# Regrouping the Vector engine's work on the last unit of the edge pass: end sums, total, residual, statistics and variance

A Trainium2 kernel in raw Bass, reviewed for correctness before it was run.

## The reference

~~~python
import numpy as np
import jax
import jax.numpy as jnp
def _softmax(x, axis=-1):
    return jax.nn.softmax(x, axis=axis)
def _gelu(x):
    return jax.nn.gelu(x, approximate=True)
def _silu(x):
    return jax.nn.silu(x)
def _sigmoid(x):
    return jax.nn.sigmoid(x)
def _layernorm(x, axis=-1, eps=1e-05):
    m = jnp.mean(x, axis=axis, keepdims=True)
    v = jnp.var(x, axis=axis, keepdims=True)
    return (x - m) / jnp.sqrt(v + eps)
def _scatter_add(tgt, idx, src, axis=0):
    return tgt.at[idx].add(src)
def _segment_sum(src, seg, n):
    return jax.ops.segment_sum(src, seg, n)
kernel_name = 'mk_adj_resnorm_d4_adj_r2_e7beaf'
def setup_inputs(seed: int=0):
    np.random.seed(seed)
    _w = jnp.asarray
    def _rec_inputs():
        import jax
        import jax.numpy as jnp
        _gk = jax.random.key(seed)
        x = -0.0005207 + 1.001 * jax.random.normal(jax.random.fold_in(_gk, 1), (64, 128, 128), jnp.float32)
        _a = jax.random.bernoulli(jax.random.fold_in(_gk, 2), 0.015625, (64, 128, 128))
        _a = jnp.logical_or(_a, jnp.swapaxes(_a, -1, -2))
        _a = jnp.logical_or(_a, jnp.eye(128, dtype=bool))
        _af = _a.astype(jnp.float32)
        adj = _af
        _nm = jnp.ones((64, 128), dtype=bool)
        nodemask = _nm
        return (x, adj, nodemask)
    x, adj, nodemask = _rec_inputs()
    def _L0_gnn_setup():
        import jax, jax.numpy as jnp
        import numpy as np
        B, N, F, H = (16, 512, 128, 128)
        key = jax.random.key(seed)
        k1, k2, k3, k4, k5 = jax.random.split(key, 5)
        x = jax.random.normal(k1, (B, N, F), dtype=jnp.float32)
        adjacency = (jax.random.uniform(k2, (B, N, N)) < 0.05).astype(jnp.float32)
        node_mask = jax.random.uniform(k3, (B, N)) < 0.9
        W1 = jax.random.normal(k4, (F, H), dtype=jnp.float32) / np.sqrt(F)
        b1 = jnp.zeros((H,), dtype=jnp.float32)
        W2 = jax.random.normal(k5, (H, F), dtype=jnp.float32) / np.sqrt(H)
        b2 = jnp.zeros((F,), dtype=jnp.float32)
        eps = jnp.zeros((1,), dtype=jnp.float32)
        return {'x': x, 'adjacency': adjacency, 'node_mask': node_mask, 'W1': W1, 'b1': b1, 'W2': W2, 'b2': b2, 'eps': eps}
    _L0_gnn_all = _L0_gnn_setup()
    _L0_gnn_in = {k: v for k, v in _L0_gnn_all.items() if k in ('W1', 'b1', 'W2', 'b2', 'eps')}
    del _L0_gnn_all
    def _L1_gnn_setup():
        import jax, jax.numpy as jnp
        import numpy as np
        key = jax.random.key(seed)
        k1, k2, k3, k4 = jax.random.split(key, 4)
        B, N, D = (8, 1024, 128)
        embeddings = jax.random.normal(k1, (B, N, D), dtype=jnp.float32)
        adjacency_matrix = jax.random.uniform(k2, (B, N, N), dtype=jnp.float32)
        cost_matrix = jax.random.uniform(k3, (B, N, N), dtype=jnp.float32)
        W = jax.random.normal(k4, (D, 2 * D), dtype=jnp.float32) * (1.0 / np.sqrt(2 * D))
        b = jnp.zeros((D,), dtype=jnp.float32)
        return {'embeddings': embeddings, 'adjacency_matrix': adjacency_matrix, 'cost_matrix': cost_matrix, 'W': W, 'b': b}
    _L1_gnn_all = _L1_gnn_setup()
    _L1_gnn_in = {k: v for k, v in _L1_gnn_all.items() if k in ('W', 'b')}
    del _L1_gnn_all
    def _L2_gnn_setup():
        import jax, jax.numpy as jnp
        import numpy as np
        def _normalize_adjacency(adj):
            N = adj.shape[-1]
            adj_self = adj + jnp.eye(N, dtype=adj.dtype)
            rowsum = adj_self.sum(axis=2)
            d_inv_sqrt = rowsum ** (-0.5)
            d_inv_sqrt = jnp.where(jnp.isinf(d_inv_sqrt), 0.0, d_inv_sqrt)
            return adj_self * d_inv_sqrt[:, :, None] * d_inv_sqrt[:, None, :]
        key = jax.random.key(seed)
        k1, k2, k3 = jax.random.split(key, 3)
        B, N, Fin, Fout = (32, 512, 128, 128)
        x = jax.random.normal(k1, (B, N, Fin), dtype=jnp.float32)
        adj = jax.random.uniform(k2, (B, N, N), dtype=jnp.float32)
        limit = float(np.sqrt(6.0 / (Fin + Fout)))
        weight = jax.random.uniform(k3, (Fin, Fout), dtype=jnp.float32, minval=-limit, maxval=limit)
        bias = jnp.zeros((Fout,), dtype=jnp.float32)
        return {'x': x, 'adj': adj, 'weight': weight, 'bias': bias}
    _L2_gnn_all = _L2_gnn_setup()
    _L2_gnn_in = {k: v for k, v in _L2_gnn_all.items() if k in ('weight', 'bias')}
    del _L2_gnn_all
    def _L3_gnn_setup():
        import jax, jax.numpy as jnp
        import numpy as np
        B, S, H, HID = (1, 512, 128, 128)
        LN_EPS = 1e-05
        def _layernorm(y, gamma, beta):
            mu = jnp.mean(y, axis=-1, keepdims=True)
            var = jnp.mean(jnp.square(y - mu), axis=-1, keepdims=True)
            return (y - mu) * jax.lax.rsqrt(var + LN_EPS) * gamma + beta
        key = jax.random.key(seed)
        ks = jax.random.split(key, 8)
        x = jax.random.normal(ks[0], (B, S, H), dtype=jnp.float32)
        adj = jax.random.uniform(ks[1], (B, S, S), dtype=jnp.float32)
        W1 = jax.random.normal(ks[2], (2 * H, HID), dtype=jnp.float32) / np.sqrt(2 * H)
        b1 = jnp.zeros((HID,), dtype=jnp.float32)
        W2 = jax.random.normal(ks[3], (HID, HID), dtype=jnp.float32) / np.sqrt(HID)
        b2 = jnp.zeros((HID,), dtype=jnp.float32)
        gamma = jnp.ones((HID,), dtype=jnp.float32)
        beta = jnp.zeros((HID,), dtype=jnp.float32)
        return {'x': x, 'adj': adj, 'W1': W1, 'b1': b1, 'W2': W2, 'b2': b2, 'gamma': gamma, 'beta': beta}
    _L3_gnn_all = _L3_gnn_setup()
    _L3_gnn_in = {k: v for k, v in _L3_gnn_all.items() if k in ('W1', 'b1', 'W2', 'b2', 'gamma', 'beta')}
    del _L3_gnn_all
    return {'x': x, 'adj': adj, 'nodemask': nodemask, 'L0_gnn_W1': _L0_gnn_in['W1'], 'L0_gnn_b1': _L0_gnn_in['b1'], 'L0_gnn_W2': _L0_gnn_in['W2'], 'L0_gnn_b2': _L0_gnn_in['b2'], 'L0_gnn_eps': _L0_gnn_in['eps'], 'L1_gnn_W': _L1_gnn_in['W'], 'L1_gnn_b': _L1_gnn_in['b'], 'L2_gnn_weight': _L2_gnn_in['weight'], 'L2_gnn_bias': _L2_gnn_in['bias'], 'L3_gnn_W1': _L3_gnn_in['W1'], 'L3_gnn_b1': _L3_gnn_in['b1'], 'L3_gnn_W2': _L3_gnn_in['W2'], 'L3_gnn_b2': _L3_gnn_in['b2'], 'L3_gnn_gamma': _L3_gnn_in['gamma'], 'L3_gnn_beta': _L3_gnn_in['beta']}
def reference(x, adj, nodemask, L0_gnn_W1, L0_gnn_b1, L0_gnn_W2, L0_gnn_b2, L0_gnn_eps, L1_gnn_W, L1_gnn_b, L2_gnn_weight, L2_gnn_bias, L3_gnn_W1, L3_gnn_b1, L3_gnn_W2, L3_gnn_b2, L3_gnn_gamma, L3_gnn_beta):
    import jax
    import jax.numpy as jnp
    def _L0_gnn_ref(x, adjacency, node_mask, W1, b1, W2, b2, eps):
        import jax, jax.numpy as jnp
        import numpy as np
        B, N, F, H = (16, 512, 128, 128)
        x_agg = jnp.einsum('bnf,bnm->bmf', x, adjacency)
        h = (1.0 + eps) * x + x_agg
        y = jnp.maximum(h @ W1 + b1, 0.0) @ W2 + b2
        return jnp.where(node_mask[..., None], y, jnp.zeros((), dtype=y.dtype))
    def _L1_gnn_ref(embeddings, adjacency_matrix, cost_matrix, W, b):
        import jax, jax.numpy as jnp
        import numpy as np
        degree = adjacency_matrix.sum(axis=-1)[:, :, None]
        sum_neighbors = jnp.einsum('bid,bij->bjd', embeddings, cost_matrix) / degree
        concatenated = jnp.concatenate([embeddings, sum_neighbors], axis=-1)
        out = jnp.einsum('bnk,dk->bnd', concatenated, W) + b
        return jax.nn.relu(out)
    def _L2_gnn_ref(x, adj, weight, bias):
        import jax, jax.numpy as jnp
        import numpy as np
        def _normalize_adjacency(adj):
            N = adj.shape[-1]
            adj_self = adj + jnp.eye(N, dtype=adj.dtype)
            rowsum = adj_self.sum(axis=2)
            d_inv_sqrt = rowsum ** (-0.5)
            d_inv_sqrt = jnp.where(jnp.isinf(d_inv_sqrt), 0.0, d_inv_sqrt)
            return adj_self * d_inv_sqrt[:, :, None] * d_inv_sqrt[:, None, :]
        adj_norm = _normalize_adjacency(adj)
        support = jnp.einsum('bni,io->bno', x, weight)
        out = jnp.einsum('bnm,bmo->bno', adj_norm, support) + bias
        return out
    def _L3_gnn_ref(x, adj, W1, b1, W2, b2, gamma, beta):
        import jax, jax.numpy as jnp
        import numpy as np
        B, S, H, HID = (1, 512, 128, 128)
        LN_EPS = 1e-05
        def _layernorm(y, gamma, beta):
            mu = jnp.mean(y, axis=-1, keepdims=True)
            var = jnp.mean(jnp.square(y - mu), axis=-1, keepdims=True)
            return (y - mu) * jax.lax.rsqrt(var + LN_EPS) * gamma + beta
        hi = jnp.einsum('bsh,hk->bsk', x, W1[:H])
        hj = jnp.einsum('bsh,hk->bsk', x, W1[H:])
        h = jax.nn.relu(hi[:, :, None, :] + hj[:, None, :, :] + b1)
        y = jnp.einsum('bijk,kl->bijl', h, W2) + b2
        y = _layernorm(y, gamma, beta)
        out = jnp.einsum('bij,bijh->bih', adj, y)
        return out
    x = _layernorm(x + _L0_gnn_ref(x, adj, nodemask, L0_gnn_W1, L0_gnn_b1, L0_gnn_W2, L0_gnn_b2, L0_gnn_eps), axis=-1)
    x = _layernorm(x + _L1_gnn_ref(x, adj, adj, L1_gnn_W, L1_gnn_b), axis=-1)
    x = _layernorm(x + _L2_gnn_ref(x, adj, L2_gnn_weight, L2_gnn_bias), axis=-1)
    x = _layernorm(x + _L3_gnn_ref(x, adj, L3_gnn_W1, L3_gnn_b1, L3_gnn_W2, L3_gnn_b2, L3_gnn_gamma, L3_gnn_beta), axis=-1)
    return x
_drawn_inputs = setup_inputs
def setup_inputs(seed=0):
    import zlib
    import numpy as np
    out = dict(_drawn_inputs(seed))
    spreads = {'L0_gnn_b1': (0.0, 0.1),
     'L0_gnn_b2': (0.0, 0.1),
     'L1_gnn_b': (0.0, 0.1),
     'L2_gnn_bias': (0.0, 0.1),
     'L3_gnn_b1': (0.0, 0.1),
     'L3_gnn_b2': (0.0, 0.1),
     'L3_gnn_gamma': (1.0, 0.2),
     'L3_gnn_beta': (0.0, 0.1)}
    factors = {}
    for name, (base, spread) in spreads.items():
        noise = np.random.default_rng([zlib.crc32(name.encode()), seed]).standard_normal(out[name].shape)
        drawn = base * np.exp(spread * noise) if base else spread * noise
        out[name] = jnp.asarray(drawn.astype(out[name].dtype))
    for name, factor in factors.items():
        out[name] = (out[name] * factor).astype(out[name].dtype)
    return out
~~~

## The kernel before

This version passed the check below.

Parts that the change does not touch are left out, as marked.

~~~python
import concourse.bass as bass
from concourse import mybir
from contextlib import ExitStack
from functools import partial
P = 128
B = 64
GROUP = 2
GROUPS = B // GROUP
SLOTS = 4
ROUNDS = GROUPS // SLOTS
PERIOD = 24.2
APART = PERIOD / SLOTS
AGES1 = 4
UNITS = GROUPS
PERIOD3 = 16.6
GW = GROUP * P
ELL = 4
CSR = 2
SLOT_W = ELL * P
CSR_W = CSR * P
CAPACITY = CSR_W
CH = 384
TILES = CH // P
ALL_CHUNKS = -(-P * P // CH)
LN_EPS = 1e-5
FRONT = ["L0_W1", "L0_W2", "L0_b2"]
BACK = ["L1_WaT", "L1_WbT", "L2_W", "L3_W1a", "L3_W1b", "L3_W2", "L1_b", "L2_b", "L3_b2", "gamma", "beta"]
COLS = ["L0_b1", "L0_eps", "L3_b1"]
FRONT_W = len(FRONT) * P + len(COLS)
BACK_W = len(BACK) * P
def gnn_stack(nc, x_d, a_d, at_d, mask_d, diag_d, front_d, back_d, a_g, at_g, out_d):
# ... lines 32 to 34 left out
    ALU = mybir.AluOpType
    ACT = mybir.ActivationFunctionType
    AX = mybir.AxisListType
    hh_s = nc.dram_tensor("hh_scratch", (GROUPS, P, GROUP * 2 * P), f32).ap()
    res_s = nc.dram_tensor("res_scratch", (GROUPS, P, GW), f32).ap()
    ot_s = nc.dram_tensor("ot_scratch", (GROUPS, P, GW), bf16).ap()
    ctx = ExitStack()
    with ctx:
        def sb(name, shape, dt=f32):
            return ctx.enter_context(nc.sbuf_tensor(name, shape, dt))
        def sem(name):
            return ctx.enter_context(nc.semaphore(name))
        front = sb("front", [P, FRONT_W])
        back = sb("back", [P, BACK_W])
        C = {n: front[:, i * P:(i + 1) * P] for i, n in enumerate(FRONT)}
# ... lines 50 to 90 left out
        X, AT = slots("X"), slots("AT")
        A = slots("A")
        A0 = slots("A0_")
        AD = slots("AD")
# ... lines 95 to 131 left out
        TE = [sb(f"TE{q}", [P, GROUP, ELL - 1, P], f32r) for q in K2]
# ... lines 133 to 135 left out
        S = [sb(f"S{q}", [P, GROUP, CSR_W], f32r) for q in K2]
        T = [sb(f"T{q}", [P, GROUP, CSR_W], f32r) for q in K2]
        ST = [sb(f"ST{q}", [P, GROUP * CSR, P]) for q in K2]
# ... lines 139 to 151 left out
        accE = [sb(f"accE{q}", [P, GROUP, P]) for q in K2]
        tot = [sb(f"tot{q}", [P, GROUP, P]) for q in K2]
        tout = [sb(f"tout{q}", [P, GROUP, P]) for q in K2]
        ostats = [sb(f"ostats{q}", [P, GROUP, 6]) for q in K2]
# ... lines 156 to 164 left out
        bank = [ctx.enter_context(nc.psum_tensor(f"bank{n}", [P, 512], f32)) for n in range(8)]
# ... lines 166 to 177 left out
        COUNTS = GROUP * (P + 1)
# ... lines 179 to 208 left out
        assum, aesd, aerstd = ssum[0][:, 0:TILES], esd[0][:, 0:TILES], erstd[0][:, 0:TILES]
        aosb, agout, atout, ay4 = accE[0][:, 0, :], tot[0][:, 0, :], tout[0][:, 0, :], y4[0][:, 0, :]
        aA, aAT, rest, nz = (hC[:, i * P:(i + 1) * P] for i in range(4))
        rank, pos32, acc, goff = sqC[:, 0, :], sqC[:, 1, :], sqC[:, 2, :], orstd[1][:, 0:1]
# ... lines 213 to 260 left out
        def after(engine, name, n):
            engine.wait_ge(a[name], UNITS + n)
        SLOT_STORED = ROUNDS * 2 * 16 + 1
        def staggered(stages, r, counts, ages):
            times = [(at + APART * k, i, k) for i, (at, _) in enumerate(stages) for k in K4]
            for at, i, k in sorted((at % PERIOD, i, k) for at, i, k in times):
                age = int((stages[i][0] + APART * k) // PERIOD)
                assert age < AGES1
                if age in ages:
# ... lines 270 to 272 left out
        def is_last(r):
            return isinstance(r, int) and r == ROUNDS - 1
        def rounds(engine, stages, between={}, counted=()):
            def all_counts(r):
# ... lines 277 to 287 left out
        def wait_past(engine, semaphore, n):
            if not isinstance(n, int) or n > 0:
                engine.wait_ge(semaphore, n)
        T3 = {"idx": 0, "T": 2.44, "spu": 3.82, "hs": 6.51, "beg": 7.08, "Qp": 7.27, "rows": 8.02, "spl": 8.21, "kS": 11.23, "V": 11.89,
              "g0": 12.34, "T2": 14.04, "r0": 14.78, "cols": 15.16, "gc": 15.34, "kST": 15.55, "g1": 15.81, "rc": 16.63, "r1": 17.9,
              "m0": 18.3, "mc": 19.24, "s0": 19.26, "m1": 19.31, "sqc": 20.27, "d0": 20.97, "s1": 21.21, "dc": 21.5, "d1": 23.51,
              "std": 23.58, "rec": 24.31, "w": 25.33, "x0": 25.58, "yn": 25.84, "x1": 25.92, "a1": 28.54, "a2": 29.78, "sc": 31.11,
              "tot": 33.56, "gm": 33.91, "rs": 34.76, "st": 35.78, "ag": 37.68, "fstd": 38.76, "frec": 41.49, "om": 43.47, "sh": 46.57,
              "app": 49.01}
        AGES = 4
        START3, EARLY, CATCH, COUNTED = 216.0, 5.0, 25.0, 217.0
        def at_end(u):
            return isinstance(u, int) and u == UNITS - 1
        def flow(stages, p, counts, ages):
            times = [(at + PERIOD3 / 2 * q, i, q) for i, (at, _) in enumerate(stages) for q in K2]
            for at, i, q in sorted((at % PERIOD3, i, q) for at, i, q in times):
                age = int((stages[i][0] + PERIOD3 / 2 * q) // PERIOD3)
                assert age < AGES
                if age in ages:
                    stages[i][1](q, 2 * (p - age) + q, lambda d=0: counts(q - 2 * age - d))
        def passage(dense, edges, once=()):
            plan = [(at, 0, i, 0, stage) for i, (at, stage) in enumerate(once)]
            for i, (at, stage) in enumerate(dense):
                for k in K4:
                    for r in range(ROUNDS):
                        if r + int((at + APART * k) // PERIOD) >= ROUNDS - 1:
                            plan.append((PERIOD * r + at + APART * k, 1, i, k, partial(stage, k, r, SLOTS * r + k + 1)))
            for i, (at, stage) in enumerate(edges):
                for q in K2:
                    for p in range(AGES):
                        if p + int((at + PERIOD3 / 2 * q) // PERIOD3) < AGES:
                            u = 2 * p + q
                            then = PERIOD3 / 2 * u + at
                            plan.append((START3 + then - EARLY * max(0.0, 1 - then / CATCH), 2, i, u, partial(stage, q, u, partial(lambda u, d=0: u + 1 - d, u))))
            for _, _, _, _, call in sorted(plan, key=lambda x: x[:4]):
                call()
        def units(engine, stages, counted=()):
            last = UNITS // 2 - 1
            def constant(p):
                return lambda d: 2 * p + 1 + d
            with engine.Fori(AGES, last) as p:
                counts = {d: engine.snap(2 * p + 1 + d) for d in range(-2 * AGES, 2)}
# ... lines 330 to 340 left out
        def _(sp):
# ... lines 342 to 347 left out
            def next_x(k, r, n):
                if not is_last(r):
                    sp.wait_ge(s["t0_done"], n)
                    load(X[k][:, :, :], x_d, SLOTS * (r + 1) + k, x_loaded[k])
            def next_at(k, r, n):
                if not is_last(r):
                    sp.wait_ge(s["sums_psum"], n)
                    sp.wait_ge(s["ai_done"], n)
# ... lines 356 to 358 left out
            def next_a(k, r, n):
                if not is_last(r):
                    sp.wait_ge(s["xT_psum"], n)
                    load(A[k][:, :, :], a_d, SLOTS * (r + 1) + k, a_loaded[k])
# ... lines 363 to 383 left out
            def next_ot(q, u, count):
                if not isinstance(u, int) or u < UNITS - 2:
                    sp.wait_ge(b["QT_psum"], count())
                    load_ot(u + 2, q)
            def next_h(q, u, count):
                if not isinstance(u, int) or u < UNITS - 2:
                    sp.wait_ge(b["split_done"], count())
                    sp.wait_ge(b["hs_ready"], count())
                    load_h(u + 2, q)
            def next_res(q, u, count):
                if not isinstance(u, int) or u < UNITS - 2:
                    sp.wait_ge(b["tout_ready"], count())
                    load_res(u + 2, q)
# ... lines 397 to 399 left out
            dense_stages = [(24.2, next_a), (25.28, next_x), (25.66, next_at), (26.27, keep(ot, ot_s, "ot_ready", ot_stored)),
                     (58.51, keep(res, res_s, "res_ready", stored)), (69.62, keep(hh, hh_s, "hh_ready", stored))]
            edge_stages = [(T3["idx"] + 0.5, next_ot), (max(T3["spl"], T3["hs"]) + 1.5, next_h), (T3["rs"] + 0.8, next_res), (T3["app"] + 1.0, store)]
            rounds(sp, dense_stages)
            passage(dense_stages, edge_stages, once=[(ROUNDS // 2 * PERIOD + PERIOD * 3, first_units)])
# ... lines 405 to 410 left out
            with sp.If(fullest > CAPACITY):
                for q in K2:
                    sp.wait_ge(out_stored[q], UNITS // 2 * 16 + 1)
                def load_adj(g):
                    sp.dma_start(aA[:, :], a_g[bass.ds(g, 1), :, :].rearrange("o p c -> p (o c)")).then_inc(a["A_loaded"], 16)
# ... lines 416 to 429 left out
            for q in K2:
                sp.wait_ge(out_stored[q], UNITS // 2 * 16 + 1)
        @block.gpsimd
        def _(pool):
# ... lines 434 to 504 left out
            def add_bias2(k, r, n):
                if isinstance(r, int) and r == 0:
                    pool.wait_ge(s_center, 1)
                pool.wait_ge(s["x2_ready"], n)
# ... lines 509 to 526 left out
            def add_halves(q, u, count):
                if at_end(u):
                    return
                pool.wait_ge(b["ymE0_ready"], count())
                pool.wait_ge(b["ymE1_ready"], count())
                nc.gpsimd.tensor_tensor(half[:, :, :, :], ym[q][:, :, 0:2, :], ym[q][:, :, 2:4, :], ALU.add).then_inc(b["half_done"], 1)
            def add_pairs(q, u, count):
                if at_end(u):
                    return
                pool.wait_ge(b["half_done"], count())
                wait_past(pool, b["tot_ready"], count(2))
                nc.gpsimd.tensor_tensor(accE[q][:, :, :], half[:, :, 0, :], half[:, :, 1, :], ALU.add).then_inc(b["accE_ready"], 1)
            def times_gamma(q, u, count):
                if at_end(u):
                    return
                pool.wait_ge(b["tot_ready"], count())
                nc.gpsimd.tensor_tensor(tot[q][:, :, :], tot[q][:, :, :], spread_rows(C["gamma"]), ALU.mult).then_inc(b["gout_done"], 1)
            def add_residual(q, u, count):
                if at_end(u):
                    return
                pool.wait_ge(gres_loaded[q], (u - q) * 8 + 16)
                pool.wait_ge(b["gout_done"], count())
                wait_past(pool, b["out_ready"], count(2))
                nc.gpsimd.tensor_tensor(tout[q][:, :, :], tot[q][:, :, :], gRES[q][:, :, :], ALU.add).then_inc(b["tout_ready"], 1)
            def weights(q, u, count):
                if at_end(u):
                    return
                if isinstance(u, int) and u == 0:
                    pool.wait_ge(most_done, 1)
                pool.wait_ge(b["erstd_ready"], count())
# ... lines 557 to 569 left out
            dense_stages = [(3.9, add_scaled), (20.34, add_identity), (20.37, mark_edges), (26.78, find_holes), (28.51, keep_counts), (33.57, negate_mean),
                     (34.21, make_shift), (34.26, guard_root), (35.9, scale_adj), (37.09, add_bias2), (48.2, residual)]
            edge_stages = [(T3["spl"], split_lower), (T3["hs"], add_ends), (T3["a1"], add_halves), (T3["a2"], add_pairs), (T3["gm"], times_gamma),
                      (T3["rs"], add_residual), (T3["w"], weights), (T3["om"], out_mean), (T3["sh"], out_shift)]
            rounds(pool, dense_stages, between={0: index_constants}, counted=(1,))
            passage(dense_stages, edge_stages)
# ... lines 576 to 598 left out
        def _(act):
# ... lines 600 to 658 left out
            def keep_Q(q, u, count):
                if isinstance(u, int) and u == 0:
                    act.wait_ge(off_ready, 1)
                act.wait_ge(b["TE_ready"], count())
# ... lines 663 to 704 left out
            def apply_out(q, u, count):
                if at_end(u):
                    return
                act.wait_ge(b["oshift_ready"], count())
# ... lines 709 to 713 left out
            dense_stages = [(6.13, keep_hT), (9.59, relu_u), (18.14, ln_std(0)), (22.88, keep_xT), (25.51, keep_sums), (26.81, keep_p), (29.16, root_rowsum),
                     (32.43, ln_std(1)), (34.71, apply1), (37.63, keep_gT), (44.5, ln_std(2)), (46.32, apply2), (51.26, keep_x3T),
                     (54.46, keep_hh)]
            edge_stages = [(T3["spu"], split_upper), (T3["Qp"], keep_Q), (T3["kS"], keep_S), (T3["kST"], keep_ST), (T3["r0"], hidden_ell(0)),
                      (T3["r1"], hidden_ell(1)), (T3["rc"], hidden_csr), (T3["s0"], square_ell(0)), (T3["s1"], square_ell(1)),
                      (T3["sqc"], square_csr), (T3["std"], spread), (T3["fstd"], out_std), (T3["app"], apply_out)]
            rounds(act, dense_stages, between={0: identities})
            passage(dense_stages, edge_stages)
# ... lines 722 to 746 left out
        def _(dve):
# ... lines 748 to 854 left out
                                                          xb[k][:, g, :], ALU.mult, ALU.add)
                last.then_inc(s["t2_done"], 1)
            stats0, var0, rstd0, apply0 = layer_norm(0)
            stats1, var1, rstd1, _ = layer_norm(1)
            stats2, var2, rstd2, _ = layer_norm(2)
            def cast_counts():
                dve.wait_ge(s["found_ready"], GROUPS)
                dve.wait_ge(s["unlike_done"], GROUPS)
                nc.vector.tensor_copy(flaw[:, B:B + GROUPS], flawed[:, :])
                nc.vector.tensor_scalar(cnt[:, :].rearrange("p (u g) -> p u g", g=GROUP), found[:, :, :], float(ELL), 0.0,
                                        ALU.subtract, ALU.max).then_inc(cnt_ready, 1)
                nc.vector.tensor_tensor(fits[:, :, 0:GROUP * ELL].rearrange("p u (g d) -> p u g d", g=GROUP),
                                        place[:, :].unsqueeze(1).unsqueeze(1).to_broadcast([P, GROUPS, GROUP, ELL]),
                                        found[:, :, :].unsqueeze(3).to_broadcast([P, GROUPS, GROUP, ELL]), ALU.is_lt)
            def fullest_graph():
                dve.wait_ge(count_psum, 1)
                nc.vector.tensor_copy(off[:, :], off_ps)
                nc.vector.tensor_scalar(off2[:, :], off_ps, 2.0, None, ALU.mult).then_inc(off_ready, 1)
                nc.vector.tensor_tensor(fits[:, :, GROUP * ELL:ROWS3].rearrange("p u (g c) -> p u g c", g=GROUP),
                                        listed[:, :].unsqueeze(1).unsqueeze(1).to_broadcast([P, GROUPS, GROUP, CSR]),
                                        graph_ps.rearrange("p (u g) -> p u g", g=GROUP).unsqueeze(3).to_broadcast([P, GROUPS, GROUP, CSR]), ALU.is_lt)
                nc.vector.tensor_reduce(most[0:1, 0:1], graph_ps[0:1, :], AX.X, ALU.max)
                nc.vector.tensor_reduce(most[0:1, 1:2], flaw_ps[0:1, :], AX.X, ALU.max).then_inc(most_done, 1)
                dve.wait_ge(most_done, 1)
                nc.vector.scalar_tensor_tensor(most[0:1, 0:1], most[0:1, 1:2], float(P * P), most[0:1, 0:1], ALU.mult, ALU.add).then_inc(most_done, 1)
                dve.wait_ge(most_done, 2)
                nc.vector.tensor_scalar(most_i[0:1, :], most[0:1, 0:1], float(P * P), 0.0, ALU.min, ALU.max).then_inc(most_ready, 1)
            def spread_last(ap, width=P):
                return ap.unsqueeze(2).to_broadcast([P, ap.shape[1], width])
            def begin(q, u, count):
                if isinstance(u, int) and u == 0:
                    dve.wait_ge(off_ready, 1)
                wait_past(dve, b["ST_psum"], count(2))
                for g in K2:
                    last = nc.vector.tensor_scalar(begun[q][:, g, :], edge[:, 0:CSR_W], off[:, bass.ds(u * GROUP + g, 1)], None, ALU.is_ge)
                last.then_inc(b["begun_ready"], 1)
            def slot_edges(q, u, count):
                dve.wait_ge(b["QT_psum"], count())
                wait_past(dve, b["HE1_psum"], count(2))
                nc.vector.tensor_tensor(TE[q][:, :, :, :], QT_ps.unsqueeze(2).to_broadcast([P, GROUP, ELL - 1, P]),
                                        odd[:, :, :].unsqueeze(1).to_broadcast([P, GROUP, ELL - 1, P]), ALU.is_equal).then_inc(b["TE_ready"], 1)
            def list_edges(q, u, count):
                dve.wait_ge(b["V_psum"], count())
                wait_past(dve, b["HC_psum"], count(2))
                nc.vector.tensor_tensor(T[q][:, :, :], SV_ps, edge7[:, :].unsqueeze(1).to_broadcast([P, GROUP, CSR_W]),
                                        ALU.is_equal).then_inc(b["T_ready"], 1)
            def sums_ell(g):
                def stage(q, u, count):
                    dve.wait_ge(b[f"sqE{g}_ready"], count())
                    wait_past(dve, b["esd_ready"], count(2))
                    nc.vector.tensor_reduce(ssum[q][:, g * ELL:(g + 1) * ELL], sqE[g][:, :, :], AX.X, ALU.add).then_inc(b[f"ssE{g}_ready"], 1)
                return stage
            def sums_csr(q, u, count):
                dve.wait_ge(b["sqC_ready"], count())
                wait_past(dve, b["esd_ready"], count(2))
                nc.vector.tensor_reduce(ssum[q][:, 2 * ELL:ROWS3], sqC[:, :, :], AX.X, ALU.add).then_inc(b["ssC_ready"], 1)
            def invert(q, u, count):
                dve.wait_ge(b["esd_ready"], count())
                wait_past(dve, b["wE_ready"], count(2))
                nc.vector.reciprocal(erstd[q][:, :], esd[q][:, :]).then_inc(b["erstd_ready"], 1)
                if at_end(u):
                    dve.wait_ge(b["erstd_ready"], count())
                    wait_past(dve, b["yC_ready"], count(2))
                    dve.wait_ge(b["wE_ready"], count(1))
                    nc.vector.tensor_tensor(wE[q][:, :], erstd[q][:, :], fits[:, u, :], ALU.mult).then_inc(b["wE_ready"], 1)
            def weigh_ell(g):
                def stage(q, u, count):
                    dve.wait_ge(b["wE_ready"], count())
                    wait_past(dve, b["half_done"], count(2))
                    nc.vector.tensor_tensor(ym[q][:, g, :, :], YE_ps[g], spread_last(wE[q][:, g * ELL:(g + 1) * ELL]), ALU.mult).then_inc(b[f"ymE{g}_ready"], 1)
                return stage
            def weigh_csr(q, u, count):
                dve.wait_ge(b["wE_ready"], count())
                wait_past(dve, b["O_psum"], count(2))
                nc.vector.tensor_tensor(yC[q][:, :, :], YC_ps, spread_last(wE[q][:, 2 * ELL:ROWS3]), ALU.mult).then_inc(b["yC_ready"], 1)
            def last_ends(q, u, count):
                dve.wait_ge(b["ymE0_ready"], count())
                dve.wait_ge(b["ymE1_ready"], count())
                dve.wait_ge(b["accE_ready"], count(1))
                nc.vector.tensor_tensor(half[:, :, :, :], ym[q][:, :, 0:2, :], ym[q][:, :, 2:4, :], ALU.add).then_inc(b["half_done"], 1)
                dve.wait_ge(b["half_done"], count())
                nc.vector.tensor_tensor(accE[q][:, :, :], half[:, :, 0, :], half[:, :, 1, :], ALU.add).then_inc(b["accE_ready"], 1)
            def last_sums(q, u, count):
                dve.wait_ge(b["tot_ready"], count())
                dve.wait_ge(b["tout_ready"], count(1))
                nc.vector.tensor_tensor(tot[q][:, :, :], tot[q][:, :, :], C["gamma"].unsqueeze(1).to_broadcast([P, GROUP, P]), ALU.mult).then_inc(b["gout_done"], 1)
                dve.wait_ge(b["gout_done"], count())
                dve.wait_ge(gres_loaded[q], (u - q) * 8 + 16)
                dve.wait_ge(b["out_ready"], count(2))
                nc.vector.tensor_tensor(tout[q][:, :, :], tot[q][:, :, :], gRES[q][:, :, :], ALU.add).then_inc(b["tout_ready"], 1)
            def total(q, u, count):
                if at_end(u):
                    last_ends(q, u, count)
                dve.wait_ge(b["O_psum"], count())
                dve.wait_ge(b["accE_ready"], count())
                wait_past(dve, b["tout_ready"], count(2))
                nc.vector.tensor_tensor(tot[q][:, :, :], O_ps, accE[q][:, :, :], ALU.add).then_inc(b["tot_ready"], 1)
                if at_end(u):
                    last_sums(q, u, count)
            def out_stats(q, u, count):
                dve.wait_ge(b["tout_ready"], count())
                for g in K2:
                    last = nc.vector.bn_stats(ostats[q][:, g, :], tout[q][:, g, :])
                last.then_inc(b["ostats_done"], 1)
            def out_var(q, u, count):
                dve.wait_ge(s_const, 16)
                dve.wait_ge(b["ostats_done"], count())
                wait_past(dve, b["ostd_ready"], count(2))
                wait_past(dve, b["omean_ready"], count(2))
                for g in K2:
                    last = nc.vector.bn_aggr(omv[q][:, g, :], ostats[q][:, g, :])
                last.then_inc(b["omv_ready"], 1)
            def out_rstd(q, u, count):
                dve.wait_ge(b["ostd_ready"], count())
                wait_past(dve, b["out_ready"], count(2))
                nc.vector.reciprocal(orstd[q][:, :], ostd[q][:, :]).then_inc(b["orstd_done"], 1)
                if at_end(u):
                    dve.wait_ge(b["orstd_done"], count())
                    dve.wait_ge(out_stored[q], (u - q) * 8 + 1)
                    dve.wait_ge(b["out_ready"], count(1))
                    for g in K2:
                        last = nc.vector.tensor_scalar(y4[q][:, g, :], tout[q][:, g, :], omv[q][:, g, 0:1], orstd[q][:, g:g + 1], ALU.subtract, ALU.mult)
                    last.then_inc(b["out_ready"], 1)
            dense_stages = [(5.48, find_flaws), (14.94, sum0), (15.62, stats0), (16.57, var0), (19.4, rstd0), (20.43, apply0), (26.49, degrees), (27.21, sum1a),
                     (28.48, sum1b), (30.57, stats1), (31.6, inverse_root), (31.93, var1), (32.89, rstd1), (39.51, sum2),
                     (41.27, stats2), (42.85, var2), (44.78, rstd2)]
            edge_stages = [(T3["beg"], begin), (T3["T"], slot_edges), (T3["T2"], list_edges), (T3["d0"], sums_ell(0)), (T3["d1"], sums_ell(1)), (T3["dc"], sums_csr),
                      (T3["rec"], invert), (T3["x0"], weigh_ell(0)), (T3["x1"], weigh_ell(1)), (T3["yn"], weigh_csr),
                      (T3["tot"], total), (T3["st"], out_stats), (T3["ag"], out_var), (T3["frec"], out_rstd)]
            rounds(dve, dense_stages, between={1: center_layer3, 2: split_layer3, 3: edge_tables}, counted=(1, 2, 3))
            passage(dense_stages, edge_stages, once=[(COUNTED, cast_counts), (COUNTED + 1.2, fullest_graph)])
            units(dve, edge_stages, counted=range(-8, 1))
            dve.wait_ge(most_ready, 1)
            fullest = dve.value_load(most_i[0:1, 0:1], min_val=0, max_val=P * P)
            with dve.If(fullest > CAPACITY):
                nc.vector.tensor_scalar(edge1[:, :], edge[:, :], 1.0, None, ALU.add)
                def mark(n):
                    after(dve, "A_loaded", 16 * n)
                    nc.vector.tensor_scalar(nz[:, :], aA[:, :], 0.0, None, ALU.not_equal).then_inc(a["nz_done"], 1)
                    after(dve, "nz_done", n)
                with dve.Fori(0, B) as g:
                    mark(g + 1)
                    nc.vector.tensor_reduce(cntf[:, bass.ds(g, 1)], nz[:, :], AX.X, ALU.add).then_inc(a["counted"], 1)
                after(dve, "counted", B)
                nc.vector.tensor_copy(cnt[:, :], cntf[:, :]).then_inc(a["cnt_ready"], 1)
                after(dve, "off_psum", 1)
                nc.vector.tensor_copy(off[:, :], aoff_ps).then_inc(a["off_ready"], 1)
                after(dve, "off_ready", 1)
                def graph(p, h, g):
                    mark(g + (B + 1))
                    nc.vector.tensor_copy(goff[:, :], off[:, bass.ds(g, 1)])
                    nc.vector.memset(acc[:, :], 0.0)
                    nc.vector.tensor_tensor_scan(rank[:, :], nz[:, :], zeros[:, :], 0.0, ALU.add, ALU.add).then_inc(a["rank_done"], 1)
                    after(dve, "rank_done", g + 1)
                    nc.vector.scalar_tensor_tensor(pos32[:, :], rank[:, :], goff[:, 0:1], nz[:, :], ALU.add, ALU.mult).then_inc(a["shifted"], 1)
                    with dve.Fori(0, ALL_CHUNKS) as c:
                        n = g * ALL_CHUNKS + c + 1
                        after(dve, "shifted", n + g)
                        nc.vector.tensor_copy(apos, pos32[:, :]).then_inc(a["pos_ready"], 1)
                        nc.vector.tensor_scalar(abegun, edge[:, :], goff[:, 0:1], None, ALU.is_ge).then_inc(a["begun_ready"], 1)
                        after(dve, "V_psum", n)
                        nc.vector.tensor_tensor(aT, aV_ps, edge1[:, :], ALU.is_equal).then_inc(a["T_ready"], 1)
                        after(dve, "T_ready", n)
                        nc.vector.tensor_copy(aT16[:, :], aT.bitcast(f32)).then_inc(a["T16_ready"], 1)
                        after(dve, "M_psum", n)
                        after(dve, "ST_ready", n)
                        nc.vector.tensor_tensor(aWS, aM_ps, aST, ALU.mult).then_inc(a["WS_ready"], 1)
                        after(dve, "sq_ready", n)
                        nc.vector.tensor_reduce(assum, asq, AX.X, ALU.add).then_inc(a["ssum_ready"], 1)
                        after(dve, "sd_ready", n)
                        nc.vector.reciprocal(aerstd, aesd).then_inc(a["rstd_done"], 1)
                        after(dve, "begun_ready", n)
                        nc.vector.tensor_scalar(pos32[:, :], pos32[:, :], float(CH), None, ALU.subtract)
                        nc.vector.tensor_scalar(goff[:, :], goff[:, :], float(CH), None, ALU.subtract).then_inc(a["shifted"], 1)
                        after(dve, "O_psum", n)
                        nc.vector.tensor_tensor(acc[:, :], acc[:, :], aO_ps, ALU.add).then_inc(a["acc_done"], 1)
                        after(dve, "acc_done", n)
                    nc.vector.tensor_copy(aosb, acc[:, :]).then_inc(a["O_ready"], 1)
                    after(dve, "t_done", g + 1)
                    nc.vector.bn_stats(ostats[0][:, 0, :], atout).then_inc(a["stats_done"], 1)
                    dve.wait_ge(s_const, 16)
                    after(dve, "stats_done", g + 1)
                    nc.vector.bn_aggr(omv[0][:, 0, :], ostats[0][:, 0, :]).then_inc(a["var_ready"], 1)
                    after(dve, "ostd_ready", g + 1)
                    nc.vector.reciprocal(orstd[0][:, 0:1], ostd[0][:, 0:1]).then_inc(a["orstd_done"], 1)
                    after(dve, "orstd_done", g + 1)
                    dve.wait_ge(a["stored"], 16 * g + 1)
                    nc.vector.tensor_scalar(ay4, atout, omv[0][:, 0, 0:1], orstd[0][:, 0:1], ALU.subtract, ALU.mult).then_inc(a["out_ready"], 1)
                every_graph(dve, graph)
        @block.tensor
        def _(pe):
            pe.wait_ge(s_front, 16)
            pe.wait_ge(s_setp, 2)
            def products(out, lhs, rhs, done, bias=None):
                if bias is not None:
                    nc.tensor.matmul(out, ones_b[:, :], bias[:, :, :], start=True, stop=False)
                for g in range(GROUP):
                    last = nc.tensor.matmul(out[:, g, :], lhs(g), rhs(g), start=bias is None,
                                            stop=bias is None or g == GROUP - 1)
                last.then_inc(s[done], 1)
            l3_w = back[:, P * BACK.index("L3_W1a"):P * (BACK.index("L3_W1a") + 2)]
            def hidden0(k, r, n):
                pe.wait_ge(s["a0_ready"], n)
                pe.wait_ge(x_loaded[k], 16 * r + 16)
                wait_past(pe, s["rT_ready"], n - 1)
                products(hT_ps, lambda g: X[k][:, g, :], lambda g: A0[k][:, g, :], "hT_psum")
            def mlp0a(k, r, n):
                pe.wait_ge(s["hT_ready"], n)
# ... lines 1063 to 1069 left out
            def mlp0b(k, r, n):
                if isinstance(r, int) and r == 0:
                    pe.wait_ge(s_bias, 1)
                wait_past(pe, s["t0_done"], n - 1)
                pe.wait_ge(s["rT_ready"], n)
                products(y_ps, lambda g: rT[k][:, g, :], lambda g: C["L0_W2"], "y_psum", bias=bias0)
            def turn1(k, r, n):
                pe.wait_ge(s["x1_ready"], n)
# ... lines 1078 to 1082 left out
            def project1(k, r, n):
                if isinstance(r, int) and r == 0:
                    pe.wait_ge(s_const, 16)
                    pe.wait_ge(s_bias, 2)
                pe.wait_ge(s["xT_ready"], n)
                wait_past(pe, s["p_ready"], n - 1)
                wait_past(pe, s["z_done"], n - 1)
                products(p_ps, lambda g: xT[k][:, g, 0:P], lambda g: C["L1_WaT"], "p_psum", bias=bias1)
                products(q_ps, lambda g: xT[k][:, g, P:2 * P], lambda g: C["L1_WbT"], "q_psum")
            def aggregate2(k, r, n):
                pe.wait_ge(s["ad_ready"], n)
                pe.wait_ge(s["x2_ready"], n)
                wait_past(pe, s["t2_done"], n - 1)
                products(gT_ps, lambda g: xn[1][k][:, g, :], lambda g: AD[k][:, g, :], "gT_psum")
            def project2(k, r, n):
                if isinstance(r, int) and r == 0:
                    pe.wait_ge(s_center, 1)
                pe.wait_ge(s["gT_ready"], n)
                products(o_ps, lambda g: gT[k][:, g, :], lambda g: l2w[:, :], "o_psum")
            def turn3(k, r, n):
                pe.wait_ge(s["x3_ready"], n)
# ... lines 1104 to 1107 left out
            def project3(k, r, n):
                pe.wait_ge(s["x3T_ready"], n)
                products(hh_ps, lambda g: x3T[k][:, g, :], lambda g: l3_w, "hh_psum")
            def count_graphs():
                pe.wait_ge(s_setp, 3)
# ... lines 1113 to 1117 left out
            def indices(q, u, count):
                if isinstance(u, int) and u == 0:
                    pe.wait_ge(s["rT_ready"], GROUPS)
                    pe.wait_ge(s_tables, 1)
# ... lines 1122 to 1127 left out
            def start_rows(q, u, count):
                if isinstance(u, int) and u == 0:
                    pe.wait_ge(s["t0_done"], GROUPS)
                pe.wait_ge(b["begun_ready"], count())
# ... lines 1132 to 1145 left out
            def gather_ell(g):
                def stage(q, u, count):
                    pe.wait_ge(b["split_done"], count())
                    pe.wait_ge(b["TE_ready"], count())
                    if isinstance(u, int) and u == 0:
                        pe.wait_ge(s["xT_ready"], GROUPS)
                    if g == 0:
# ... lines 1153 to 1163 left out
            def gather_csr(q, u, count):
                pe.wait_ge(b["split_done"], count())
                pe.wait_ge(b["T_ready"], count())
                if isinstance(u, int) and u == 0:
                    pe.wait_ge(s["p_ready"], GROUPS)
                wait_past(pe, b["hC_ready"], count(1))
# ... lines 1170 to 1180 left out
            def mlp_ell(g):
                def stage(q, u, count):
                    if isinstance(u, int) and u == 0:
                        pe.wait_ge(s["z_done"] if g == 0 else s["sums_ready"], GROUPS)
                        pe.wait_ge(s_bias, 3)
# ... lines 1186 to 1190 left out
            def mlp_csr(q, u, count):
                if isinstance(u, int) and u == 0:
                    pe.wait_ge(s["t2_done"], GROUPS)
                pe.wait_ge(b["hC_ready"], count())
                wait_past(pe, b["yC_ready"], count(1))
                project(YC_ps, hC, GROUP * CSR, "YC_psum")
            def scatter(q, u, count):
                if isinstance(u, int) and u == 0:
                    pe.wait_ge(s["hh_ready"], GROUPS)
                pe.wait_ge(b["yC_ready"], count())
# ... lines 1201 to 1206 left out
            dense_stages = [(5.87, hidden0), (7.19, mlp0a), (12.19, mlp0b), (21.57, count_row), (22.18, turn1), (24.73, project1), (36.61, aggregate2),
                     (38.48, project2), (49.49, turn3), (54.26, project3)]
            edge_stages = [(T3["idx"], indices), (T3["rows"], start_rows), (T3["V"], place_rows), (T3["cols"], start_columns), (T3["g0"], gather_ell(0)),
                      (T3["g1"], gather_ell(1)), (T3["gc"], gather_csr), (T3["m0"], mlp_ell(0)), (T3["m1"], mlp_ell(1)), (T3["mc"], mlp_csr),
                      (T3["sc"], scatter)]
            rounds(pe, dense_stages)
            pe.wait_ge(s_ident, 1)
# ... lines 1214 to 1255 left out
def kernel(x, adj, nodemask, L0_gnn_W1, L0_gnn_b1, L0_gnn_W2, L0_gnn_b2, L0_gnn_eps, L1_gnn_W, L1_gnn_b,
# ... lines 1257 to 1282 left out
    ap = {n: nc.dram_tensor(n, a.shape, mybir.dt.from_np(a.dtype), kind="ExternalInput").ap() for n, a in arrays.items()}
    out = nc.dram_tensor("out", (B, P, P), mybir.dt.float32, kind="ExternalOutput").ap()
# ... lines 1285 to 1289 left out
~~~

## The change

The tail of the edge pass is a serial chain on its last unit, so the change starts that unit's Vector work sooner. The half sums, the total, the gamma product and the residual add of unit 31 now follow directly after its second weighting stage. Its statistics and variance are issued right behind unit 30's variance. The `middle_*` wrappers leave all other units on the schedule they had and skip the stages already done for the last one.

~~~diff
--- before.py
+++ after.py
@@ -921,8 +921,12 @@
                 def stage(q, u, count):
                     dve.wait_ge(b["wE_ready"], count())
                     wait_past(dve, b["half_done"], count(2))
                     nc.vector.tensor_tensor(ym[q][:, g, :, :], YE_ps[g], spread_last(wE[q][:, g * ELL:(g + 1) * ELL]), ALU.mult).then_inc(b[f"ymE{g}_ready"], 1)
+                    if at_end(u) and g == 1:
+                        last_ends(q, u, count)
+                        total(q, u, count)
+                        last_sums(q, u, count)
                 return stage
             def weigh_csr(q, u, count):
                 dve.wait_ge(b["wE_ready"], count())
                 wait_past(dve, b["O_psum"], count(2))
@@ -942,16 +946,12 @@
                 dve.wait_ge(gres_loaded[q], (u - q) * 8 + 16)
                 dve.wait_ge(b["out_ready"], count(2))
                 nc.vector.tensor_tensor(tout[q][:, :, :], tot[q][:, :, :], gRES[q][:, :, :], ALU.add).then_inc(b["tout_ready"], 1)
             def total(q, u, count):
-                if at_end(u):
-                    last_ends(q, u, count)
                 dve.wait_ge(b["O_psum"], count())
                 dve.wait_ge(b["accE_ready"], count())
                 wait_past(dve, b["tout_ready"], count(2))
                 nc.vector.tensor_tensor(tot[q][:, :, :], O_ps, accE[q][:, :, :], ALU.add).then_inc(b["tot_ready"], 1)
-                if at_end(u):
-                    last_sums(q, u, count)
             def out_stats(q, u, count):
                 dve.wait_ge(b["tout_ready"], count())
                 for g in K2:
                     last = nc.vector.bn_stats(ostats[q][:, g, :], tout[q][:, g, :])
@@ -974,14 +974,26 @@
                     dve.wait_ge(b["out_ready"], count(1))
                     for g in K2:
                         last = nc.vector.tensor_scalar(y4[q][:, g, :], tout[q][:, g, :], omv[q][:, g, 0:1], orstd[q][:, g:g + 1], ALU.subtract, ALU.mult)
                     last.then_inc(b["out_ready"], 1)
+            def middle_total(q, u, count):
+                if not at_end(u):
+                    total(q, u, count)
+            def middle_stats(q, u, count):
+                if not at_end(u):
+                    out_stats(q, u, count)
+            def middle_var(q, u, count):
+                if not at_end(u):
+                    out_var(q, u, count)
+                if isinstance(u, int) and u == UNITS - 2:
+                    out_stats(q + 1, u + 1, lambda d=0: count(d - 1))
+                    out_var(q + 1, u + 1, lambda d=0: count(d - 1))
             dense_stages = [(5.48, find_flaws), (14.94, sum0), (15.62, stats0), (16.57, var0), (19.4, rstd0), (20.43, apply0), (26.49, degrees), (27.21, sum1a),
                      (28.48, sum1b), (30.57, stats1), (31.6, inverse_root), (31.93, var1), (32.89, rstd1), (39.51, sum2),
                      (41.27, stats2), (42.85, var2), (44.78, rstd2)]
             edge_stages = [(T3["beg"], begin), (T3["T"], slot_edges), (T3["T2"], list_edges), (T3["d0"], sums_ell(0)), (T3["d1"], sums_ell(1)), (T3["dc"], sums_csr),
                       (T3["rec"], invert), (T3["x0"], weigh_ell(0)), (T3["x1"], weigh_ell(1)), (T3["yn"], weigh_csr),
-                      (T3["tot"], total), (T3["st"], out_stats), (T3["ag"], out_var), (T3["frec"], out_rstd)]
+                      (T3["tot"], middle_total), (T3["st"], middle_stats), (T3["ag"], middle_var), (T3["frec"], out_rstd)]
             rounds(dve, dense_stages, between={1: center_layer3, 2: split_layer3, 3: edge_tables}, counted=(1, 2, 3))
             passage(dense_stages, edge_stages, once=[(COUNTED, cast_counts), (COUNTED + 1.2, fullest_graph)])
             units(dve, edge_stages, counted=range(-8, 1))
             dve.wait_ge(most_ready, 1)
~~~

## The check

The check is the build for the chip, then a run in the instruction-level simulator with its race detector on. The run must end, and the outputs must be finite and agree with the reference within bounds. The ways it can end:

A. it passes
B. a data race: two accesses to the same memory (SBUF, PSUM or DRAM) that nothing orders, a PSUM bank conflict among them
C. a semaphore race: a wait that different increments can meet, or an increment or clear that is not ordered with a wait and can change what the wait sees
D. deadlock or hang: instructions wait on each other for ever, whether the build finds the cycle, the simulator stops, or the run times out
E. NaN or inf turns up in an output or on the way
F. wrong values: finite, but they differ from the reference by more than the check allows
G. a read of memory that was never written or still holds another tile's data, or an access out of bounds
H. the build refuses the kernel: no space, an operand or instruction that the hardware rules do not allow, or a check of the builder such as low-precision accumulation
I. the chip stops the program with an error

## The review, before the run

The arithmetic is unchanged. Only the order of Vector instructions in the last passes moves, so the main risk is an in-order queue that blocks on something behind itself.

**Order on the Vector queue.** `flow` sorts by `(at % PERIOD3, i, q)`, which is the order of `8.3*u + at`. The relevant Vector times are:
- frec(29): 240.7 + 41.49 = 282.19
- tot(30): 249 + 33.56 = 282.56
- x0(31): 282.88
- yn(31): 283.14
- x1(31): 283.22
- st(30): 284.78
- ag(30): 286.68
- frec(30): 290.49

The old `total(31)` stood at 290.86, behind st(30), ag(30) and frec(30). The new block sits at 283.22, ahead of all three.

**Waits inside the moved block (u = 31, `count()` = 32).**
- `accE_ready` ≥ 31 needs Pool's `add_pairs(30)` at 278.78, which depends on x0(30) and x1(30). Safe.
- `O_psum` ≥ 32 needs PE's `scatter(31)`, which waits on `yC_ready`. `weigh_csr(31)` at 283.14 is already issued, and tot(30) has released the O bank. Safe.
- `tout_ready` ≥ 31 needs Pool's `times_gamma(30)` and `add_residual(30)`. They need tot(30) and `out_ready` ≥ 29, that is `apply_out(28)` at 281.41 on the Scalar engine. Safe.
- `gres_loaded[1]` ≥ 256 is the sixteenth load, issued by `next_res(29)` once `tout_ready` reaches 30. Safe.
- `dve.wait_ge(b["out_ready"], count(2))` asks for 30, so `apply_out(29)` must have finished. This is the doubtful one.

**Who supplies `out_ready` = 30.** `apply_out(29)` waits on `oshift_ready` from Pool's `out_shift(29)` at 287.27. Its inputs are ag(29) and frec(29), both ahead of x1(31) on the Vector queue, so the data is available.

The Scalar queue is the obstacle. `apply_out(29)` stands at 240.7 + 49.01 = 289.71. `out_std(30)` stands at 249 + 38.76 = 287.76, ahead of it. In pass 17 the residues are 5.56 for `fstd` with q = 0, age 2, and 7.51 for `app` with q = 1, age 3.

`out_std(30)` takes unit 30's variance, so it must wait for `omv_ready` = 31. The body is left out, but it is the step between `out_var`'s `omv_ready` and `out_rstd`'s wait on `ostd_ready`. Unit 30's `omv_ready` increment comes from `out_var(30)` inside `middle_var(30)`, at 286.68 on the Vector queue, behind x1(31).

The cycle closes:
- Vector at x1(31), in `last_sums`, waits for `apply_out(29)`.
- Scalar cannot reach `apply_out(29)` because it waits at `out_std(30)`.
- `out_std(30)` waits for `out_var(30)`, which is queued behind x1(31) on Vector.

Only 29 increments of `out_ready` have happened by then, from units 0 to 28. No other engine supplies the thirtieth: the Vector engine's own increment belongs to unit 31 and comes later still.

The earlier version escaped because ag(30) at 286.68 preceded total(31) at 290.86, and `apply_out(29)` at 289.71 could run. The wait cannot be dropped either, since `tout[1]` is still the input of `apply_out(29)`.

**Other checks.**
- `lambda d=0: count(d - 1)` gives 32 - d for unit 31, and `q + 1` is 1. Correct.
- The moved helpers are closures defined before any stage runs. No build problem.
- `half`, `accE[1]`, `tot[1]` and `tout[1]` keep their waits. No new race appears before the stall.
- Shapes, dtypes and numerics are untouched.

The remaining doubt is the elided tail of `units`. It would have to order the Scalar stages differently from `flow`, and nothing shown suggests that.

Least trusted place: `last_sums` called from `weigh_ell(1)`, at its wait on `out_ready`.

Chances: A 4%, B 1%, C 1%, D 92%, E 0%, F 1%, G 0%, H 1%, I 0%.

Forecast: D

## The result

The version deadlocked.

~~~text
DeadlockException: Deadlock detected!
simulate(): machine quiescent with 8 timeline(s) still parked — deadlock:
  core 0 I-2141: parked on SemWait { wait: SyncWait { sync_type: semaphore, id: 237, ant_name: Some("u_omv_ready"), wait_mode: sem_ge_imm, wait_value: Some(31), wait_reg: None }, receive_overhead_ns: 8 }
  core 0 I-3709: parked on SemWait { wait: SyncWait { sync_type: semaphore, id: 237, ant_name: Some("u_omv_ready"), wait_mode: sem_ge_imm, wait_value: Some(31), wait_reg: None }, receive_overhead_ns: 4 }
  core 0 I-5923: parked on SemWait { wait: SyncWait { sync_type: semaphore, id: 242, ant_name: Some("u_out_ready"), wait_mode: sem_ge_imm, wait_value: Some(30), wait_reg: None }, receive_overhead_ns: 7 }
  core 0 I-5925: parked on DeviceAcquire { device: Engine { engine: DVE, component: WAIT_STAGE }, role: OTHER, parts: DeviceParts { mask: 65535, mode: 0 } }
  core 0 I-5926: parked on DeviceAcquire { device: Engine { engine: DVE, component: WAIT_STAGE }, role: OTHER, parts: DeviceParts { mask: 65535, mode: 0 } }
  core 0 I-5929: parked on DeviceAcquire { device: Engine { engine: DVE, component: WAIT_STAGE }, role: OTHER, parts: DeviceParts { mask: 65535, mode: 0 } }
  core 0 I-748: parked on SemWait { wait: SyncWait { sync_type: semaphore, id: 242, ant_name: Some("u_out_ready"), wait_mode: sem_ge_imm, wait_value: Some(30), wait_reg: None }, receive_overhead_ns: 0 }
  core 0 I-8363: parked on SemWait { wait: SyncWait { sync_type: semaphore, id: 97, ant_name: Some("barrier_Pool_Activation_PE_DVE_SP_release"), wait_mode: sem_ge_imm, wait_value: Some(1), wait_reg: None }, receive_overhead_ns: 12 }
  Core 0: DVE waits for ACT, ACT waits for DVE.
  The program has branches, so an instruction said to be still to come may never run.
  Core 0: DVE is stuck at I-5923 (TensorTensor, kernel.py:948): u_out_ready (Sem242) is 29 and must be >= 30. ACT I-3714 (Activation, kernel.py:711) would add 1, but comes 4 instructions after I-3709, where ACT is stuck; 2 more instructions would add to it.
  Core 0: ACT is stuck at I-3709 (EventSemaphore, just before kernel.py:704): u_omv_ready (Sem237) is 30 and must be >= 31. DVE I-5932 (BNStatsAggregate, kernel.py:965) would add 1, but comes 6 instructions after I-5923, where DVE is stuck; 3 more instructions would add to it.
  Core 0: PL is stuck at I-2141 (EventSemaphore, just before kernel.py:564): u_omv_ready (Sem237) is 30 and must be >= 31. DVE I-5932 (BNStatsAggregate, kernel.py:965) would add 1, but comes 6 instructions after I-5923, where DVE is stuck; 3 more instructions would add to it.
[cut]
~~~

## The repair

A later version passed the same check. Against the failing version:

~~~diff
--- before.py
+++ after.py
@@ -938,48 +938,47 @@
                 nc.vector.tensor_tensor(half[:, :, :, :], ym[q][:, :, 0:2, :], ym[q][:, :, 2:4, :], ALU.add).then_inc(b["half_done"], 1)
                 dve.wait_ge(b["half_done"], count())
                 nc.vector.tensor_tensor(accE[q][:, :, :], half[:, :, 0, :], half[:, :, 1, :], ALU.add).then_inc(b["accE_ready"], 1)
             def last_sums(q, u, count):
                 dve.wait_ge(b["tot_ready"], count())
                 dve.wait_ge(b["tout_ready"], count(1))
                 nc.vector.tensor_tensor(tot[q][:, :, :], tot[q][:, :, :], C["gamma"].unsqueeze(1).to_broadcast([P, GROUP, P]), ALU.mult).then_inc(b["gout_done"], 1)
                 dve.wait_ge(b["gout_done"], count())
                 dve.wait_ge(gres_loaded[q], (u - q) * 8 + 16)
-                dve.wait_ge(b["out_ready"], count(2))
-                nc.vector.tensor_tensor(tout[q][:, :, :], tot[q][:, :, :], gRES[q][:, :, :], ALU.add).then_inc(b["tout_ready"], 1)
+                nc.vector.tensor_tensor(gRES[q][:, :, :], tot[q][:, :, :], gRES[q][:, :, :], ALU.add).then_inc(b["tout_ready"], 1)
             def total(q, u, count):
                 dve.wait_ge(b["O_psum"], count())
                 dve.wait_ge(b["accE_ready"], count())
                 wait_past(dve, b["tout_ready"], count(2))
                 nc.vector.tensor_tensor(tot[q][:, :, :], O_ps, accE[q][:, :, :], ALU.add).then_inc(b["tot_ready"], 1)
             def out_stats(q, u, count):
                 dve.wait_ge(b["tout_ready"], count())
                 for g in K2:
-                    last = nc.vector.bn_stats(ostats[q][:, g, :], tout[q][:, g, :])
+                    last = nc.vector.bn_stats(ostats[q][:, g, :], (gRES if at_end(u) else tout)[q][:, g, :])
                 last.then_inc(b["ostats_done"], 1)
             def out_var(q, u, count):
                 dve.wait_ge(s_const, 16)
                 dve.wait_ge(b["ostats_done"], count())
                 wait_past(dve, b["ostd_ready"], count(2))
                 wait_past(dve, b["omean_ready"], count(2))
                 for g in K2:
                     last = nc.vector.bn_aggr(omv[q][:, g, :], ostats[q][:, g, :])
                 last.then_inc(b["omv_ready"], 1)
             def out_rstd(q, u, count):
                 dve.wait_ge(b["ostd_ready"], count())
                 wait_past(dve, b["out_ready"], count(2))
                 nc.vector.reciprocal(orstd[q][:, :], ostd[q][:, :]).then_inc(b["orstd_done"], 1)
                 if at_end(u):
                     dve.wait_ge(b["orstd_done"], count())
                     dve.wait_ge(out_stored[q], (u - q) * 8 + 1)
                     dve.wait_ge(b["out_ready"], count(1))
                     for g in K2:
-                        last = nc.vector.tensor_scalar(y4[q][:, g, :], tout[q][:, g, :], omv[q][:, g, 0:1], orstd[q][:, g:g + 1], ALU.subtract, ALU.mult)
+                        last = nc.vector.tensor_scalar(y4[q][:, g, :], gRES[q][:, g, :], omv[q][:, g, 0:1], orstd[q][:, g:g + 1], ALU.subtract, ALU.mult)
                     last.then_inc(b["out_ready"], 1)
             def middle_total(q, u, count):
                 if not at_end(u):
                     total(q, u, count)
             def middle_stats(q, u, count):
                 if not at_end(u):
                     out_stats(q, u, count)
             def middle_var(q, u, count):
                 if not at_end(u):
~~~

## Which parts matter

Each of these was run through the same check:

- only the part of the repair at lines 947 to 948 (from `dve.wait_ge(b["out_ready"], count(2))`) of the failing version: gave wrong values ("output 0 (64, 128, 128): relative error 1.512e-01 (under 2e-2 is asked for); farthest at (63, 110, 100): 1.9803776741027832 for -2.3700573444366455")
- only the part of the repair at lines 957 to 957 (from `last = nc.vector.bn_stats(ostats[q][:, g, :], tout[q][:, g, :])`) of the failing version: deadlocked, as before
- only the part of the repair at lines 976 to 976 (from `last = nc.vector.tensor_scalar(y4[q][:, g, :], tout[q][:, g, :], omv[q`) of the failing version: deadlocked, as before
- the repair without its part at lines 947 to 948 (from `dve.wait_ge(b["out_ready"], count(2))`) of the failing version: deadlocked, as before
- the repair without its part at lines 957 to 957 (from `last = nc.vector.bn_stats(ostats[q][:, g, :], tout[q][:, g, :])`) of the failing version: gave wrong values ("output 0 (64, 128, 128): relative error 1.203e-01 (under 2e-2 is asked for); farthest at (63, 11, 55): 15.787546157836914 for 3.5565907955169678")
- the repair without its part at lines 976 to 976 (from `last = nc.vector.tensor_scalar(y4[q][:, g, :], tout[q][:, g, :], omv[q`) of the failing version: gave wrong values ("output 0 (64, 128, 128): relative error 1.924e-01 (under 2e-2 is asked for); farthest at (63, 79, 55): 20.10285758972168 for 1.675083041191101")

## Why

**Fault.** The change calls `last_sums` for the last unit from `weigh_ell(1)`. There it meets a wait whose increment depends on Vector work queued later.

**Code order on Vector.** `flow` sorts by `(at % PERIOD3, i, q)` within a pass, which gives the order of `PERIOD3 / 2 * u + at`. `weigh_ell(1)` of unit 31 stands at 257.3 + 25.92 = 283.22. Unit 30's `middle_var` stands at 249 + 37.68 = 286.68, so it is later. The moved block contains:

`dve.wait_ge(b["out_ready"], count(2))`

For unit 31 `count()` is 32, so this asks for 30.

**Code order on Scalar.** `out_std` of unit 30 stands at 249 + 38.76 = 287.76. `apply_out` of unit 29 stands at 240.7 + 49.01 = 289.71, so it is later.

**Who waits for whom.** Each unit adds one to `out_ready`, so the thirtieth comes from `apply_out` of unit 29. Each unit adds one to `omv_ready`, so the thirty-first comes from `out_var` of unit 30.
- Vector stops at kernel.py:948 with `out_ready` at 29, needing 30.
- The increment, Scalar's I-3714 at kernel.py:711, lies inside `apply_out`, behind I-3709.
- Scalar stops at I-3709, just before kernel.py:704, with `omv_ready` at 30, needing 31.
- That increment, Vector's I-5932 at kernel.py:965, is the `bn_aggr` of `out_var`, six instructions behind I-5923.

The tool says the same: "DVE waits for ACT, ACT waits for DVE." Pool also waits for `omv_ready` 31, but the reported cycle does not pass through it. The earlier version passed because `total` of unit 31 stood at 290.86, behind `middle_var`'s predecessor `out_var` of unit 30.

**Repair.** The wait protected `tout[1]`. Units 29 and 31 share that buffer, and the last unit's residual add overwrote it. Lines 947 to 948 delete the wait and write the sum into `gRES[q]` instead. This is a cure: the last unit no longer touches `tout[1]`, so there is nothing to wait for. `gRES[1]` is free to take the sum, because its load for unit 31 is awaited through `gres_loaded[q]`, the add is elementwise in place, and `next_res` issues no load when it is called for unit 30 or 31, so nothing reloads the buffer after unit 31's data.

The partial runs divide the work:
- Lines 947 to 948 alone end the deadlock but give wrong values. The repair without them deadlocks as before. They alone break the cycle.
- Lines 957 and 976, each applied alone, deadlock. They have no part in the cycle.
- The repair without line 957 computes statistics from `tout[1]`. Without line 976 it applies them to `tout[1]`. Both give wrong values, with the farthest element in graph 63, which belongs to unit 31. These lines move the readers to the new buffer.

**Not settled.** No run separates deleting the wait from changing the destination. Deleting only the wait is not run. It would let Vector overwrite `tout[1]` with nothing shown to order that after `apply_out` of unit 29. The body of `out_std` and all but the first lines of `apply_out` are left out. Their roles are read from the line numbers in the message and from the stage names.

## On a chip

It would hang a chip too: two in-order queues each wait for a semaphore increment that sits behind the other's blocked instruction, and no timing can free them. This rests on the code's order and on the Trainium skill, whose "TensorE: Matmul & The Clock Gate" page calls the Scalar and Vector queues strict FIFO and whose "Debugging Trainium Hangs" page lists unsatisfiable semaphore waits as a cause of hangs. No chip run is shown.

## The review in hindsight

The review was right, in both cause and letter. The deciding step was to take the one wait it called doubtful, put a number on it (30), and look for the supplier's place in its own queue rather than stop at "the data is available".

It set `out_std(30)` at 287.76 ahead of `apply_out(29)` at 289.71, then `out_var(30)` at 286.68 behind the moved block at 283.22. Its forecast that "Only 29 increments of `out_ready` have happened by then" is the tool's reading exactly. It inferred that `out_std` waits for `omv_ready` from a body that is left out, and said so; the message bears it out.

Its remark "The wait cannot be dropped either" holds for the destination as written, as the review's own reason shows. The repair drops the wait by giving the last unit another destination.

## What to carry to other kernels

When a stage is moved earlier on an in-order engine queue, list every wait it carries. For each one, find the instruction that gives the needed count and everything ahead of it on its own engine, and check that none of that needs work now queued behind the moved stage. Where a wait only protects a buffer that is about to be overwritten, writing to a buffer that is already free removes the dependency, but every later reader must move with it. The partial runs show that missing one reader turns the deadlock into wrong values.
